# A change to a kernel

A Trainium2 kernel in raw Bass. Each change is traced through the code before it is run; then its result is given, and at the end why.

## The inputs

From the reference program:

~~~python
kernel_name = 'mk_gnn_preln_d2_gnn_r16_6123b6'
~~~

The reference program's inputs, by name, type and shape:

~~~text
x: float32 [3125, 256]
src: int32 [100000]
dst: int32 [100000]
edge_weight: float32 [100000]
L0_gnn_W1: float32 [256, 256]
L0_gnn_b1: float32 [256]
L0_gnn_g1: float32 [256]
L0_gnn_be1: float32 [256]
L0_gnn_W2: float32 [256, 256]
L0_gnn_b2: float32 [256]
L0_gnn_g2: float32 [256]
L0_gnn_be2: float32 [256]
L0_gnn_Wp: float32 [256, 256]
L0_gnn_bp: float32 [256]
L1_gnn_W1: float32 [256, 512]
L1_gnn_attn_l1: float32 [8, 64]
L1_gnn_attn_r1: float32 [8, 64]
L1_gnn_W2: float32 [512, 256]
L1_gnn_attn_l2: float32 [1, 256]
L1_gnn_attn_r2: float32 [1, 256]
~~~

## The kernel

This version passes the check below. Parts that the changes do not touch are left out, as marked.

~~~python
from contextlib import ExitStack
import concourse.bass as bass
from concourse import mybir
F32 = mybir.dt.float32
I32 = mybir.dt.int32
BF16 = mybir.dt.bfloat16
F8 = mybir.dt.float8e4
ALU = mybir.AluOpType
ACT = mybir.ActivationFunctionType
AX = mybir.AxisListType.X
P = 128
N = 3125
NB = 25
NP = NB * P
LAST = N - (NB - 1) * P
E = 100000
CH = 256
# ... lines 18 to 20 left out
JH = J // 2
EH = P * JH
NS = E // CH + NB
# ... lines 24 to 27 left out
BIG = 1.0e30
EPS = 1e-5
SPLIT = 13
# ... lines 31 to 36 stand in the diff
SB = 16
NSL = 13
SL0 = 8
# ... lines 40 to 56 left out
        self.sem, self.n, self.at = sem, 0, {}
    def inc(self, name=None):
        self.n += 1
        if name is not None:
            self.at[name] = self.n
        return self.sem, 1
    def last(self):
        return self.sem, self.n
# ... lines 65 to 74 left out
for b_ in ORDER:
    i_ = 0 if b_ == NB - 1 else b_ // 4
# ... lines 77 to 101 left out
for i_, g_ in enumerate(g_ for g_ in range(NG) if g_ not in OWN):
# ... lines 103 to 116 left out
for i_ in range(6):
    JOBS.setdefault(9 + 4 * i_, []).append(("fold", i_))
    JOBS.setdefault(49 + 4 * i_, []).append(("count", i_))
for i_ in range(3):
    JOBS.setdefault(33 + 4 * i_, []).append(("neg", i_))
for i_ in range(6):
    JOBS.setdefault(113 + i_, []).append(("turned", i_ // 3, i_ % 3))
for i_ in range(2):
# ... lines 125 to 131 left out
def program(nc, x, src, dst, ew, w1, b1, g1, be1, w2, b2, g2, be2, wp, bp,
            gw1, al1, ar1, gw2, al2, ar2, out):
    ctx = ExitStack()
    with ctx:
        def sb(name, shape, dt=F32):
            return ctx.enter_context(nc.sbuf_tensor(name, shape, dt))
        def sem(name):
            return ctx.enter_context(nc.semaphore(name))
# ... lines 140 to 156 left out
        a4 = sb("a4", [P, 2080])
        a5 = sb("a5", [P, 1792])
        src_n = sb("src_n", [P, J], I32)
        dst_n = sb("dst_n", [P, J], I32)
        mid = sb("mid", [P, 2 * J + 2048])
# ... lines 162 to 168 stand in the diff
        at_end = sb("at_end", [4, P], I32)
        wts = sb("wts", [P, 4384])
        w1s, w2s, wps = (wts[:, 512 * i:512 * (i + 1)].rearrange("p (k n) -> p k n", k=2) for i in range(3))
# ... lines 172 to 174 left out
        iota = sb("iota", [P, P])
# ... lines 176 to 183 left out
        pidx = sb("pidx", [P, 1])
        kidx = sb("kidx", [P, 1])
        small = sb("small", [P, 512])
# ... lines 187 to 193 stand in the diff
        mv = sb("mv", [P, NB, 2])
        rstd = sb("rstd", [P, NB])
        nmr = sb("nmr", [P, NB])
        nmu = sb("nmu", [P, NB])
        mhalf = sb("mhalf", [P, 1])
        mzero = sb("mzero", [P, 1])
        elr = sb("elr", [P, NB, 16])
        den = sb("den", [P, NB, 8])
        sidx = sb("sidx", [P, NB], I32)
# ... lines 203 to 207 left out
        bnd = sb("bnd", [1, 3], I32)
        bsrc = sb("bsrc", [P, NB])
        bcol = sb("bcol", [P, 8])
        bmax = sb("bmax", [8, 1])
        tbl = sb("tbl", [P, 3, 200], BF16)
        ps = ctx.enter_context(nc.psum_tensor("ps", [P, 8 * 512], F32))
# ... lines 214 to 219 stand in the diff
        def bc(ap, shape):
            return ap.to_broadcast(shape)
        def col(ap, w):
            return bc(ap.rearrange("p (k o) -> p k o", o=1), [P, ap.shape[1], w])
        def every(ap, n):
            return bc(ap.rearrange("p (o d) -> p o d", o=1), [P, n, ap.shape[1]])
# ... lines 226 to 229 left out
        hb = oh[:, :, :, :].rearrange("p a b c -> p a (b c)")
# ... lines 231 to 234 left out
        last = a3[0:1, 5500:5500 + 3 * P].bitcast(I32)
# ... lines 236 to 270 left out
        sti = a6[:, 1564:1564 + J].bitcast(I32)
        trb = [a4[:, o:o + 448].bitcast(BF16).rearrange("p (g e) -> p g e", e=P) for o in (0, 448)]
        rows2f = a6[:, 0:3072]
        rows2 = rows2f.bitcast(I32).rearrange("p (k u w) -> p k u w", k=4, u=2)
        rf2 = a4[:, 896:1920].rearrange("p (k w) -> p k w", k=4)
        ytw, ytf = a6[:, 0:256], a6[:, 256:512]
        temp = a1[:, 0:TB, :]
        obb = a1f[:, TB * D:TB * D + 2560].bitcast(BF16).rearrange("p (u n) -> p u n", u=2)
        obo = a1f[:, TB * D + 2560:TB * D + 3840].bitcast(F8).rearrange("p (u n) -> p u n", u=2)
# ... lines 280 to 285 stand in the diff
        etmp = a3[:, 0:4096].rearrange("p (u n) -> p u n", n=512)
        feat2 = a0[:, 0:NB * (D + 1)].rearrange("p (b w) -> p b w", w=D + 1)
        mpiece = [a0[:, 6425:6425 + PC], a0[:, 6425 + PC:6425 + 2 * PC], a3[:, 0:PC]]
        msmall = a4[:, 0:HX]
# ... lines 290 to 293 left out
        src2 = a1f[:, 2100:2100 + J].bitcast(I32)
# ... lines 295 to 308 left out
        def ysl(slot, K=2):
# ... lines 310 to 325 left out
        ot_in = {H: [sem(f"ot{H}_in{u}") for u in range(OT[H])] for H in (8, 1)}
        bnd_in, bsrc_in = sem("bnd_in"), sem("bsrc_in")
        gh_in = [sem(f"gh_in{r}") for r in range(NR)]
        ex_in = [sem(f"ex_in{q}") for q in range(8)]
        out_done = sem("out_done")
        consts = sem("consts")
# ... lines 332 to 337 left out
        hist_mm = sem("hist_mm")
        pe_turn, act_y = sem("pe_turn"), sem("act_y")
# ... lines 340 to 351 stand in the diff
        SCALED = {}
        for number_, steps_ in ((1, CONV1), (2, CONV2)):
            for t_ in sorted(steps_):
# ... lines 355 to 367 stand in the diff
                e.wait_ge(*V.last())
                e.tensor_copy(small[:, 32:32 + NB], smalli[:, 32:32 + NB]).then_inc(*V.inc())
                e.wait_ge(*V.last())
                e.tensor_tensor(small[:, 64:64 + NB], small[:, 32:32 + NB], ioc[:, 0:NB], ALU.add).then_inc(*V.inc())
                cmp = small[:, 128:128 + 24 * n].rearrange("p (k b) -> p k b", k=n)
                e.wait_ge(*V.last())
                e.tensor_tensor(cmp, col(sio[:, 0:n], 24), bc(small[:, 65:65 + 24].rearrange("p (o b) -> p o b", o=1), [P, n, 24]),
                                ALU.is_ge).then_inc(*V.inc())
                bs, cs, nbs = (small[:, o + 8 * i:o + 8 * i + n] for i in range(3))
# ... lines 377 to 379 left out
                e.tensor_scalar(nbs, bs, -128.0, None, ALU.mult).then_inc(*V.inc())
                e.tensor_tensor(cs, sio[:, 0:n], bs, ALU.subtract).then_inc(*V.inc())
                e.wait_ge(*V.last())
                e.tensor_scalar(cs, cs, float(top - 1), None, ALU.min).then_inc(*V.inc())
                e.wait_ge(*V.last())
                e.tensor_copy(smalli[:, ci:ci + n], cs).then_inc(*V.inc(name))
            def fold(g, at, k, i, n, c, H):
                e.wait_ge(*V.last())
                e.tensor_tensor(ftmp[:, 0:n], g[:, k, 0:n], at[:, i, :], ALU.mult).then_inc(*V.inc())
                e.wait_ge(*V.last())
                e.tensor_reduce(g[:, k, c:c + H], ftmp[:, 0:n].rearrange("p (h d) -> p h d", h=H), AX, ALU.add).then_inc(*V.inc())
# ... lines 391 to 444 left out
            e.tensor_copy(at_end[:, :], bank(4)[0:4, 2 * P:3 * P]).then_inc(*V.inc("regs"))
# ... lines 446 to 495 left out
            def job(name):
# ... lines 497 to 554 left out
                elif kind == "neg":
# ... lines 556 to 559 left out
                    elif name[1] == 1:
                        e.wait_ge(*V.last())
                        e.tensor_scalar(negh[:, :], negh[:, :], BIG, -BIG, ALU.mult, ALU.add).then_inc(*V.inc())
                        e.tensor_scalar(negt[:, :], negt[:, :], BIG, -BIG, ALU.mult, ALU.add).then_inc(*V.inc())
                    else:
# ... lines 565 to 567 left out
                        for c in (0, JH):
                            e.tensor_tensor_scan(firstm[:, c:c + JH], negh[:, c:c + JH], negh[:, c:c + JH], 0.0, ALU.add, ALU.min).then_inc(*V.inc())
                            e.tensor_tensor_scan(lastm[:, c:c + JH][:, ::-1], negt[:, c:c + JH][:, ::-1], negt[:, c:c + JH][:, ::-1], 0.0,
                                                 ALU.add, ALU.min).then_inc(*V.inc("row ends"))
                elif kind == "pas":
                    e.wait_ge(pe_prep, PREP["pas"])
                    e.tensor_copy(pas[:, :, :], mp[1][0:8, :].rearrange("p (w n) -> p w n", w=2)).then_inc(*V.inc("pas"))
                    e.memset(cte[:, 0:1], -BIG).then_inc(*V.inc("ends"))
                elif kind == "count":
                    if name[1] == 0:
                        e.wait_ge(*V.last())
                        e.memset(cnt, 0.0).then_inc(*V.inc())
                        e.tensor_scalar(small[:, 32:32 + NB], ioc[:, 0:NB], float(P), -0.5, ALU.mult, ALU.add).then_inc(*V.inc("thresholds"))
                    for b in (1 + 2 * name[1], 2 + 2 * name[1]):
                        e.wait_ge(*V.last())
                        e.tensor_scalar(junk1, dst_n[:, :], float(P * b), None, ALU.is_lt, ALU.add, accum_out=small[:, b:b + 1]).then_inc(*V.inc())
                elif kind == "counts":
                    e.wait_ge(counts_act, NB - SPLIT)
                    e.wait_ge(*V.last())
                    e.tensor_scalar(small[:, SPLIT:NB], small[:, 64 + SPLIT:64 + NB], float(J), 0.5, ALU.add, ALU.mult).then_inc(*V.inc("counts"))
                elif kind == "plan":
# ... lines 589 to 594 stand in the diff
                    if part == 0:
                        if w == 0:
                            e.wait_ge(src_in, 48)
# ... lines 598 to 601 left out
                        e.tensor_scalar(sti, src_n[:, :], (127, 7)[w], None, (ALU.bitwise_and, ALU.arith_shift_right)[w]).then_inc(*V.inc())
                        e.wait_ge(*V.last())
                        e.tensor_copy(o, sti).then_inc(*V.inc(("parts", w)))
                    else:
# ... lines 606 to 608 left out
                        for g in range(g0, g1_):
                            m = min(P, J - P * g)
                            e.tensor_copy(trb[w][0:m, g, :], mp[1][0:m, P * (g - g0):P * (g - g0 + 1)]).then_inc(*V.inc(name))
# ... lines 612 to 614 left out
                elif kind == "srci":
                    e.wait_ge(pe_prep, PREP[name])
                    e.tensor_copy(srci[:, name[1], :], mp[1][:, :]).then_inc(*V.inc(name))
                elif kind == "rf2 dst":
                    e.wait_ge(*V.last())
                    for i in range(4):
                        e.tensor_scalar(rf2[:, i, :].rearrange("p (u w) -> p u w", u=2), rows2[:, i, :, P:2 * P],
# ... lines 622 to 632 stand in the diff
                h = hb[:, o % 4, :]
                if name == "stats":
                    e.wait_ge(pe_product, NB * (number - 1) + o + 1)
# ... lines 636 to 640 left out
                elif name == "gelu":
                    e.wait_ge(scaled, SCALED[number, "stats", o])
                    e.scalar_tensor_tensor(out=h, in0=h, scalar=nmu[:, b:b + 1], in1=vec[:, ib + 1, :], op0=ALU.add, op1=ALU.mult).then_inc(*V.inc())
                    e.wait_ge(*V.last())
                    e.scalar_tensor_tensor(out=h, in0=h, scalar=rstd[:, b:b + 1], in1=vec[:, ib + 2, :],
                                           op0=ALU.mult, op1=ALU.add).then_inc(*V.inc(("h", number, o)))
# ... lines 647 to 723 left out
            def tables(H, el_sb, r):
# ... lines 725 to 734 left out
                e.wait_ge(*V.last())
                e.tensor_copy(tv[2], r).then_inc(*V.inc(("look", H)))
            def found(H, i, to):
# ... lines 738 to 744 stand in the diff
            def border():
                t = a0[:, 9800:10000].rearrange("p (h b) -> p h b", h=8)
                e.tensor_tensor(t, elr[:, :, 0:8].rearrange("p b h -> p h b"), bc(bsrc[:, :].rearrange("p (o b) -> p o b", o=1), [P, 8, NB]),
# ... lines 748 to 750 left out
            def er_sweeps(pause):
# ... lines 752 to 764 left out
                e.tensor_reduce(bmax[:, :], mp[0][0:8, 384:512], AX, ALU.max).then_inc(*V.inc())
                e.tensor_tensor_scan(cte[:, 1:2 * P + 1], pas[:, 0, :], mp[0][0:8, 0:2 * P], -BIG, ALU.add, ALU.max).then_inc(*V.inc("er ct"))
# ... lines 767 to 769 left out
                e.scalar_tensor_tensor(out=bmax[:, :], in0=bmax[:, :], scalar=0.2, in1=bmax[:, :], op0=ALU.mult, op1=ALU.max).then_inc(*V.inc())
# ... lines 771 to 782 left out
            def leaky(u, c0, c1):
# ... lines 784 to 829 left out
            def first_half():
# ... lines 831 to 844 left out
                for i in range(LOOKS_A):
                    g, q, m, _ = LOOKUPS[8][i]
# ... lines 847 to 849 left out
                    else:
                        for _ in steps:
                            pass
                        found(8, i, small[:, 400:432].rearrange("p (t h) -> p t h", h=8))
                        e.wait_ge(*V.last())
                        n = JH - j0
                        e.tensor_copy(elv[:, 8 * j0:8 * JH], small[:, 400:400 + 8 * n]).then_inc(*V.inc())
                        e.tensor_tensor(ers[1][:, 0:8 * (m - n)], ers[1][:, 0:8 * (m - n)], small[:, 400 + 8 * n:400 + 8 * m], ALU.add).then_inc(*V.inc())
# ... lines 858 to 860 left out
                        next(steps, None)
                for _ in leaky(0, 292, JH):
# ... lines 863 to 870 stand in the diff
                n = (i - LOOKS_A) % 4
                t = foundb[(i - LOOKS_A) // 4 % 2]
                found(8, i, t[:, 32 * n:32 * n + 8 * m].rearrange("p (t h) -> p t h", h=8))
                if n == 3 or i == len(LOOKUPS[8]) - 1:
                    to = 16 * g + q + m - JH
                    w = 32 * n + 8 * m
                    o = ers[1][:, 8 * to - w:8 * to]
                    e.wait_ge(*V.last())
                    e.tensor_tensor(o, o, t[:, 0:w], ALU.add).then_inc(*V.inc())
                    found_to[0] = to
# ... lines 881 to 892 left out
            def source_block(g):
                m = min(16, J - 16 * g)
                e.tensor_tensor(ohh2[SRC_AT[g]][:, 0:m, :], every(iotab[:, 0:NB], m), col(hib2[:, 16 * g:16 * g + m], NB), ALU.is_equal).then_inc(*V.inc())
            def attention2():
# ... lines 897 to 963 left out
                def output(i):
                    u = 4 * (i % 2)
                    b0, n, p = (4 * i, 4, P) if i >= 0 else (NB - 1, 1, SMALL)
                    acc = ps[0:p, 512 * u:512 * (u + n)].rearrange("p (j w) -> p j w", j=n)
# ... lines 968 to 972 left out
                    for j in range(n):
                        b = b0 + j
                        e.scalar_tensor_tensor(out=xres[0:p, b, :], in0=acc[:, j, 0:D], scalar=deg[0:p, b:b + 1], in1=xres[0:p, b, :],
                                               op0=ALU.mult, op1=ALU.add).then_inc(*V.inc(("out", i)))
# ... lines 977 to 993 left out
            first_half()
            for i in AFTER[-1]:
# ... lines 996 to 1013 stand in the diff
                    for i in range(n):
                        e.wait_ge(ex_in[(s + i) % 8], 16 * (s // 8 + 1))
                    e.tensor_copy(exps_ps[:, s % 8:s % 8 + n, :], exb[:, s % 8:s % 8 + n, :]).then_inc(head_ex, 1)
# ... lines 1017 to 1032 stand in the diff
            e.wait_ge(*V.last())
            for name, b in HEADS2:
                u = 2 * (b % 4)
# ... lines 1036 to 1043 left out
                if name == "elu":
                    e.tensor_tensor(blk, blk, col(den[:, b, :], 64), ALU.mult).then_inc(*V.inc())
# ... lines 1046 to 1056 left out
        LOOK = {8: (4, 256), 1: (16, 32)}
        LOOKUPS = {}
        for H, groups in GROUPS.items():
            LOOKUPS[H] = []
            for g in groups:
                jn = min(16, J - 16 * g)
                for q in range(0, jn, LOOK[H][0]):
                    LOOKUPS[H].append((g, q, min(LOOK[H][0], jn - q), q + LOOK[H][0] >= jn))
        LOOK0 = {8: 0, 1: len(LOOKUPS[8])}
        SEAT = {H: {g_: k_ for k_, g_ in enumerate(groups)} for H, groups in GROUPS.items()}
        LOOKS_A = sum(16 * g + q < JH for g, q, _, _ in LOOKUPS[8])
        ER_AT = 6
# ... lines 1069 to 1078 stand in the diff
            own = Steps(act_own)
            junk_a = yt[:, :, :].rearrange("p u n -> p (u n)")
            sgn = small[:, 208:208 + NSL]
            e.wait_ge(consts, NCONST)
            e.wait_ge(pe_prep, PREP["bcast chunks 2"])
            for k in range(1, NSL, 2):
                e.activation(junk_a[:, 0:N1], pbig[2][:, 0:N1], ACT.Sign, bias=sioh[:, k:k + 1], scale=-1.0, accum_out=sgn[:, k:k + 1]).then_inc(*own.inc())
                e.wait_ge(*own.last())
                e.activation(smalli[:, k:k + 1], sgn[:, k:k + 1], ACT.Copy, bias=N1 / 2, scale=0.5).then_inc(act_chunks, 1)
                e.activation(small[:, 128 + k:129 + k], sgn[:, k:k + 1], ACT.Copy, bias=N1 / 2, scale=0.5).then_inc(act_chunks, 1)
            e.wait_ge(x_in[0], 16)
            for b in range(NB):
                if b == 12:
                    e.wait_ge(x_in[1], 32)
                e.wait_ge(*own.last())
                e.activation(junk_a[:, 0:D], xres[:, b, :], ACT.Copy, accum_out=mv[:, b, 0:1]).then_inc(*own.inc())
            e.wait_ge(*own.last())
            e.activation(nmu[:, :], mv[:, :, 0], ACT.Copy, scale=-1.0 / D).then_inc(act_stat, 1)
            e.wait_ge(act_stat, 1)
            for b in range(NB):
                if b:
                    e.wait_ge(act_stat, b + 1)
                e.activation(junk_a[:, 0:D], xres[:, b, :], ACT.Square, bias=nmu[:, b:b + 1], accum_out=mv[:, b, 1:2]).then_inc(act_stat, 1)
# ... lines 1102 to 1111 left out
            ends = e.alloc_register("pair_end")
# ... lines 1113 to 1130 left out
            for number, steps in ((1, CONV1), (2, CONV2)):
                for t in range(max(steps) + 1):
# ... lines 1133 to 1145 left out
                    for name, o in steps[t]:
# ... lines 1147 to 1164 left out
                        elif name == "keep":
# ... lines 1166 to 1171 left out
                            e.activation(staged[:, u, :].rearrange("p (h w) -> p h w", w=65)[:, :, 0:64],
                                         bank(7).rearrange("p (h w) -> p h w", w=64), ACT.Copy).then_inc(act_keep, 1)
                    if number == 1:
                        for name in JOBS.get(t, ()):
                            if name[0] == "count":
                                if name[1] == 0:
                                    e.wait_ge(*V("thresholds"))
                                for b in (SPLIT + 2 * name[1], SPLIT + 2 * name[1] + 1):
                                    if b > SPLIT:
                                        e.wait_ge(counts_act, b - SPLIT)
                                    e.activation(junk_act, dst_n[:, :], ACT.Sign, bias=small[:, 32 + b:33 + b], scale=-1.0,
                                                 accum_out=small[:, 64 + b:65 + b]).then_inc(counts_act, 1)
            def exps(u):
                hf = JH * 4
# ... lines 1186 to 1205 stand in the diff
                    u = 2 * (b % 4)
                    e.wait_ge(*V("elu", b))
# ... lines 1208 to 1212 left out
                elif name == "keep":
                    pb = bank(PB3[b % 4])
                    e.wait_ge(pe_heads2, b + 1)
                    e.activation(feat2[:, b, 0:D], pb[:, 0:D], ACT.Copy).then_inc(act_heads2, 1)
                    e.activation(elr[:, b, 0:2], pb[:, D:D + 2], ACT.Copy).then_inc(act_heads2, 1)
            def node_row(k):
                w = min(512, NP - 512 * k)
                e.wait_ge(rows2_mm, 2 * NTH2[k] - 1)
                e.activation(rows_d[0][:, 512 * k:512 * k + w], bank(4 * (k % 2))[:, 0:w], ACT.Copy).then_inc(act_rows, 1)
            node_row(6)
            for t, (i, hi) in enumerate(TILES2):
# ... lines 1224 to 1227 left out
                e.activation(c, c, ACT.Exp, bias=els[:, 1, hi:hi + 1]).then_inc(act_coef, 1)
        def tensor(e):
# ... lines 1230 to 1269 left out
            for s in range(S):
# ... lines 1271 to 1290 left out
                e.matmul(ps[:, bass.ds(c, W2)].rearrange("p (k d) -> p k d", k=2), lo, mvr[:, b % RB, g, 2:4, :, z], start=False, stop=True,
                         skip_group_check=True)
                e.matmul(ps[:, bass.ds(c, WC)], lo, mvr[:, b % RB, g, 0, :, z], start=False, stop=True, skip_group_check=True)
                e.matmul(ps[:, bass.ds(c, WC)], lo, mvr[:, b % RB, g, 1, :, z], start=False, stop=True,
                         skip_group_check=True).then_inc(slot_done, 1)
# ... lines 1296 to 1299 left out
            def dense(number, t):
# ... lines 1301 to 1314 left out
                acc = [bank(2 * (i % 2) + f) for f in range(2)]
# ... lines 1316 to 1319 left out
                for f in range(2):
                    m = e.matmul(acc[f].rearrange("p (x d) -> p x d", x=8), X[:, hi, P * f:P * (f + 1)], a, start=(hi == 0), stop=end,
                                 skip_group_check=True)
# ... lines 1323 to 1419 left out
            e.matmul(mp[0][:, 0:NB], ones[:, :], deg[:, :], start=True, stop=True).then_inc(pe_prep, 1)
            e.matmul(mp[0][:, 32:32 + NB], upper[:, :], deg[:, :], start=True, stop=True).then_inc(pe_prep, 1)
# ... lines 1422 to 1429 left out
            def look(H, i):
                W = H * NB
                per, stride = LOOK[H]
                g, q, m, _ = LOOKUPS[H][i]
# ... lines 1434 to 1440 stand in the diff
                    e.wait_ge(*V("look", H))
# ... lines 1442 to 1448 stand in the diff
                        e.matmul(pp[:, k, 0:W], ot[0:100, 16 * P + P * c:16 * P + P * (c + 1)], nbf[0:100, (q + k) % 4, :], start=True, stop=False)
                    for z in range(3):
                        t = e.matmul(pp[:, k, 0:W], ot[:, (q + k) * P:(q + k + 1) * P], tbl[:, z, 0:W], start=(H == 1 and z == 0), stop=(z == 2))
                t.then_inc(pe_look, 1)
            def carry(u):
                e.wait_ge(V.sem, V.at["max col", u])
                for w in range(2):
                    t = e.transpose(mp[0][0:8, P * w:P * (w + 1)], heads(fvs)[:, 0 if w else JH - 1, :], ident[:, :])
# ... lines 1457 to 1463 left out
            def first_half():
                for i in range(LOOKS_A):
                    look(8, i)
                    if i == MARK["er col"] + 2:
# ... lines 1468 to 1470 left out
                        e.transpose(mp[0][0:8, 384:512], bcol[:, :], ident[:, :]).then_inc(pe_carry, 1)
# ... lines 1472 to 1482 left out
            def attention2():
# ... lines 1484 to 1501 left out
                for t, (i, hi) in enumerate(TILES2):
# ... lines 1503 to 1510 left out
                    for j in range(4 if i >= 0 else 1):
                        p = P if i >= 0 else SMALL
# ... lines 1513 to 1528 stand in the diff
                if s == MARK["max col", 1]:
# ... lines 1530 to 1536 stand in the diff
                    e.wait_ge(act_y, TURN[3, name, b] - 1)
                    turn(3, name, b, etmp[:, 2 * (b % 4), :], 4, tp[b % 2])
                elif name == "product":
# ... lines 1540 to 1545 left out
        def gpsimd(e):
            own = Steps(pool_own)
            e.iota(iota[:, :], [[1, P]], base=0, channel_multiplier=0, allow_small_or_imprecise_dtypes=True).then_inc(consts, 1)
            e.iota(iotab[:, :], [[1, P]], base=0, channel_multiplier=0, allow_small_or_imprecise_dtypes=True).then_inc(consts, 1)
# ... lines 1550 to 1566 stand in the diff
            e.memset(ends[:, 1:2], 5000).then_inc(consts, 1)
            e.tensor_scalar(sioh[:, :], sio[:, :], 0.5, None, ALU.add).then_inc(consts, 1)
            e.wait_ge(tab_in, 64)
            for k in range(NSL):
                e.wait_ge(*((act_chunks, k + 1) if k % 2 else V("slot chunks", k)))
                e.indirect_dma_start(out=srows[:, k, :], out_offset=None, in_=tab_d,
                                     in_offset=bass.IndirectOffsetOnAxis(ap=smalli[:, k:k + 1], axis=0)).then_inc(srows_in[k >= SL0], 16)
            def scale(b, mark, n=1):
                r, m, q = (t[:, b:b + n] for t in (rstd, nmu, nmr))
                e.wait_ge(*mark)
                e.tensor_scalar(r, mv[:, b:b + n, 1], EPS, None, ALU.add).then_inc(*own.inc())
                e.tensor_scalar(m, mv[:, b:b + n, 0], -1.0, None, ALU.mult).then_inc(*own.inc())
                e.wait_ge(*own.last())
                e.tensor_tensor(r, r, bc(mhalf[:, :], [P, n]), ALU.pow).then_inc(*own.inc())
                e.wait_ge(*own.last())
                e.tensor_tensor(q, m, r, ALU.mult).then_inc(scaled, 1)
            for b in range(0, NB, GRP):
                r, m, q = (t[:, b:b + GRP] for t in (rstd, nmu, nmr))
                e.wait_ge(act_stat, b + GRP + 1)
                e.tensor_scalar(r, mv[:, b:b + GRP, 1], 1.0 / D, EPS, ALU.mult, ALU.add).then_inc(*own.inc())
                e.wait_ge(*own.last())
                e.tensor_tensor(r, r, bc(mhalf[:, :], [P, GRP]), ALU.pow).then_inc(*own.inc())
                e.wait_ge(*own.last())
                e.tensor_tensor(q, m, r, ALU.mult).then_inc(scaled, 1)
            for t in range(max(CONV1) + 1):
# ... lines 1592 to 1594 left out
                for name in JOBS.get(t, ()):
                    if name == "gather rows2":
                        e.wait_ge(*V("plan2"))
                        e.wait_ge(*V("turned", 1, 2))
                        for k in range(4):
                            e.indirect_dma_start(out=rows2f[:, 768 * k:768 * (k + 1)].bitcast(I32), out_offset=None,
                                                 in_=tab_d.rearrange("(c u) w -> c (u w)", u=2),
                                                 in_offset=bass.IndirectOffsetOnAxis(ap=smalli[:, 67 + k:68 + k], axis=0)).then_inc(rows2_in, 16)
# ... lines 1603 to 1614 left out
            e.wait_ge(*V("look", 8))
            for u in range(4):
                e.wait_ge(st_out[u], 16 * len(range(u, NB, 4)))
            def gather_heads(s):
                r = s % NR
                if s >= NR:
                    e.wait_ge(head_mm, s - NR + 1)
                for k in range(2):
                    e.indirect_dma_start(out=hrows[2 * r + k], out_offset=None, in_=t2,
                                         in_offset=bass.IndirectOffsetOnAxis(ap=srci[:, k, s:s + 1], axis=0)).then_inc(gh_in[r], 16)
# ... lines 1625 to 1633 stand in the diff
            e.wait_ge(*V("mxn clear"))
            for k in ROWS2:
                for b in blocks_of(k):
                    e.indirect_dma_start(out=mxn[:, b:b + 1], out_offset=None, in_=mx_d, in_offset=bass.IndirectOffsetOnAxis(ap=sidx[:, b:b + 1], axis=0),
                                         bounds_check=EP - 1, oob_is_err=False).then_inc(mxn_in[k], 16)
        def sync(e):
            chunk_regs = [e.alloc_register(f"sc{i}") for i in range(4)]
# ... lines 1641 to 1747 left out
            for t in range(max(CONV2) + 2):
# ... lines 1749 to 1760 left out
                for name, o in CONV2.get(t - 1, ()):
# ... lines 1762 to 1768 left out
            AHEAD = max(k for k, i in enumerate(LAST_OF[8]) if i <= AFTER[-1][-1]) + OT[8]
            slot_of = {i: s for s, l in AFTER.items() for i in l}
# ... lines 1771 to 1777 stand in the diff
                for i, (xx, y) in enumerate(((0, hf), (hf, JH * 8))):
                    e.wait_ge(act_exp, 2 * u + i + 1)
                    e.dma_start(exd[:, xx:y], fvs[:, xx:y]).then_inc(exs_out, 16)
            e.wait_ge(*V("look", 8))
# ... lines 1782 to 1785 left out
            for g in range(3, LOOKS_A // 4 + 3):
# ... lines 1787 to 1791 left out
            for s in range(NS):
                q = s % 8
                if s >= 8 and s % 4 == 0:
                    e.wait_ge(head_ex, s // 4 - 1)
                if s % 4 == 0:
                    e.load(chunk_regs, cr[s // P:s // P + 1, s % P:s % P + 4])
                for g in later.get(s, ()):
                    one_hots_back(8, g)
                if s == written:
# ... lines 1801 to 1803 left out
                c = e.snap(chunk_regs[s % 4], min_val=0, max_val=NC - 1)
                e.dma_start(exb[:, q, :], ex_d[bass.ds(c, 1), :, :].rearrange("o p f -> (o p) f")).then_inc(ex_in[q], 16)
# ... lines 1806 to 1811 stand in the diff
                if q >= NPC:
                    e.wait_ge(*V("coefficient", NB * (i + 1) + 5 * k + 4 - 5 * NPC))
                e.dma_start(mpiece[q % NPC].rearrange("p (x n) -> p x n", x=8),
                            mt_d[8 * i:8 * (i + 1), :, 320 * k:320 * (k + 1)].rearrange("x p n -> p x n")).then_inc(mpiece_in[q % NPC], 16)
            e.wait_ge(head_mm, NS)
            for g in range(3):
                one_hots_back(1, g)
            e.wait_ge(*V("look", 1))
# ... lines 1820 to 1865 left out
~~~

## The check

Each version is built for the chip and then run in the instruction-level simulator with its race detector on. The run must end, and the outputs must be finite and agree with the reference within bounds. A version can fail by a data race, a semaphore race, a deadlock, NaN or inf, wrong values, a read of memory that it has not written, or a refusal by the build. The simulator fills memory that was never written with NaN and refuses most reads of bytes that still belong to an earlier tile.

## Change 1, to the kernel above

~~~diff
--- before.py
+++ after.py
@@ -31,6 +31,9 @@
 GRP = 5
 NR = 10
 W1 = 520
+RO = 10
+S0 = 178
+RUNS = 2 * NB
 OT = {8: 3, 1: 4}
 WIN = 4
 S = 1568
@@ -162,7 +165,11 @@
         negh, negt = mid[:, 0:J], mid[:, J:2 * J]
         ndl = mid[:, 2 * J:2 * J + 1024].rearrange("p (u n) -> p u n", u=2)
         srci = mid[:, 2 * J + 1024:].bitcast(I32).rearrange("p (u n) -> p u n", u=2)
-        br = sb("br", [4, P], I32)
+        acc_at = sb("acc_at", [4, P], I32)
+        acc_lim = sb("acc_lim", [4, P], I32)
+        run_endf = sb("run_endf", [1, 64])
+        run_end = sb("run_end", [1, 64], I32)
+        slot_no = sb("slot_no", [4, P])
         cr = sb("cr", [4, P], I32)
         at_tab = sb("at_tab", [NSL, P], I32)
         at_free = sb("at_free", [NSL, 16], I32)
@@ -187,7 +194,6 @@
         smalli = sb("smalli", [P, 80], I32)
         ends = sb("ends", [1, 2], I32)
         oh = sb("oh", [P, 4, 2, P])
-        oht = sb("oht", [P, 2, P])
         exb = sb("exb", [P, 8, 16])
         yt = sb("yt", [P, 2, 512])
         stat = sb("stat", [P, NB, 6])
@@ -214,6 +220,8 @@
         def bank(i):
             return ps[:, 512 * i:512 * (i + 1)]
         pbig = [ps[:, 1024 * i:1024 * (i + 1)] for i in range(3)]
+        def run_sum(r):
+            return pbig[(r + 1) % 2].rearrange("p (u w) -> p u w", u=2)[:, :, 0:W1 // 2]
         tp = [bank(4), bank(5)]
         mp = [bank(6), bank(7)]
         banks = tp + mp
@@ -280,6 +288,8 @@
         staged = a4[:, 0:2080].rearrange("p (u n) -> p u n", n=520)
         hpair = [a3[:, 2 * W1 * i:2 * W1 * (i + 1)] for i in range(6)] + [wts[:, 2 * W1 * i:2 * W1 * (i + 1)] for i in range(4)]
         hrows = [t[:, W1 * k:W1 * (k + 1)] for t in hpair for k in range(2)]
+        run_no = small[0:4, 128:256]
+        ohs = [oh[:, i, :, :] for i in range(4)] + [a4[:, 544 + 256 * i:800 + 256 * i].rearrange("p (k n) -> p k n", k=2) for i in range(RO - 4)]
         foundb = [t.rearrange("p b w -> p (b w)")[:, 0:128] for t in (stat[:, :, :], den[:, :, :])]
         acc1 = a0[:, :]
         a13 = acc1.rearrange("p (b h w) -> p b h w", h=8, w=65)
@@ -340,12 +350,13 @@
         pe_product, pe_project, pe_features, pe_heads2 = (sem(n) for n in ("pe_product", "pe_project", "pe_features", "pe_heads2"))
         act_gelu, act_norm, act_keep, act_exp = (sem(n) for n in ("act_gelu", "act_norm", "act_keep", "act_exp"))
         pe_look, pe_carry = sem("pe_look"), sem("pe_carry")
-        head_oh, head_mm, head_add, head_mul, head_ex = (sem(n) for n in ("head_oh", "head_mm", "head_add", "head_mul", "head_ex"))
+        head_oh, head_mm, head_mul, head_ex = (sem(n) for n in ("head_oh", "head_mm", "head_mul", "head_ex"))
+        acc_ready, acc_out = sem("acc_ready"), sem("acc_out")
         act_elu, act_heads2 = sem("act_elu"), sem("act_heads2")
-        pool_clear, pool_own = sem("pool_clear"), sem("pool_own")
+        pool_own = sem("pool_own")
         act_own = sem("act_own")
         V = Steps(sem("vector_step"))
-        NCONST = 17
+        NCONST = 18
         NACC = [3 if i == 0 else 2 for i in range(DG)]
         def acc_count(number, i):
             return (number - 1) * sum(NACC) + sum(NACC[:i])
@@ -355,13 +366,7 @@
                 for name_, o_ in steps_[t_]:
                     if name_ in ("stats", "residual"):
                         SCALED[number_, name_, o_] = NB // GRP + len(SCALED) + 1
-        def block_of(e, regs, s, table):
-            if s % 4 == 0:
-                k = s // P
-                e.load(regs, table[k:k + 1, s % P:s % P + 4])
-            return e.snap(regs[s % 4], min_val=0, max_val=NB - 1)
         def vector(e):
-            regs = [e.alloc_register(f"vb{i}") for i in range(4)]
             def plan(sh, n, top, o, ci, name):
                 e.wait_ge(*V.last())
                 e.tensor_scalar(smalli[:, 32:32 + NB], smalli[:, 0:NB], sh, None, ALU.arith_shift_right).then_inc(*V.inc())
@@ -589,6 +594,12 @@
                     e.wait_ge(pe_prep, PREP["counts"])
                     e.tensor_copy(smalli[:, 0:NB], mp[1][:, 0:NB]).then_inc(*V.inc("counted"))
                     plan(8, 4, NC, 336, 67, "plan2")
+                    e.tensor_scalar(run_endf[:, 0:NB - 1], small[0:1, 65:64 + NB], float(S0), None, ALU.min).then_inc(*V.inc())
+                    e.tensor_copy(run_endf[:, NB:2 * NB - 1], small[0:1, 65:64 + NB]).then_inc(*V.inc())
+                    e.memset(run_endf[:, NB - 1:NB], float(S0)).then_inc(*V.inc())
+                    e.memset(run_endf[:, 2 * NB - 1:64], float(NS)).then_inc(*V.inc())
+                    e.wait_ge(*V.last())
+                    e.tensor_copy(run_end[:, :], run_endf[:, :]).then_inc(*V.inc("run ends"))
                 elif kind == "turned":
                     w, part = name[1:]
                     o = (slo, shi)[w]
@@ -622,11 +633,17 @@
                                         small[:, 352 + i:353 + i], None, ALU.add).then_inc(*V.inc("rf2 dst"))
                 elif kind == "ndl":
                     e.wait_ge(pe_prep, PREP[name])
-                    e.tensor_scalar(ndl[:, name[1], :], mp[1][:, :], -1.0, None, ALU.mult).then_inc(*V.inc(name))
+                    e.tensor_copy(ndl[:, name[1], :], mp[1][:, :]).then_inc(*V.inc(name))
                 elif kind == "slots2":
                     e.wait_ge(pe_prep, PREP["slots2"])
-                    e.tensor_copy(br[:, :], mp[1][0:4, 0:P]).then_inc(*V.inc())
+                    e.tensor_scalar(run_no[:, :], slot_no[:, :], float(S0), float(NB), ALU.is_ge, ALU.mult).then_inc(*V.inc())
+                    e.wait_ge(*V.last())
+                    e.scalar_tensor_tensor(out=run_no[:, :], in0=run_no[:, :], scalar=1.0, in1=mp[1][0:4, 0:P], op0=ALU.add, op1=ALU.add).then_inc(*V.inc())
                     e.tensor_copy(cr[:, :], mp[1][0:4, P:2 * P]).then_inc(*V.inc("slots2"))
+                    e.wait_ge(*V.last())
+                    e.tensor_copy(acc_lim[:, :], run_no[:, :]).then_inc(*V.inc())
+                    e.wait_ge(*V.last())
+                    e.tensor_scalar(acc_at[:, :], acc_lim[:, :], 1, 10, ALU.bitwise_and, ALU.arith_shift_left).then_inc(*V.inc("run table"))
             def conv(number, name, o):
                 ib = 3 * (number - 1)
                 b = ORDER[o]
@@ -738,7 +755,7 @@
                 W = H * NB
                 per, stride = LOOK[H]
                 g, q, m, _ = LOOKUPS[H][i]
-                pp = pbig[i % 3 if H == 1 else RING["look", i][0]][:, 0:per * stride].rearrange("p (t w) -> p t w", w=stride)
+                pp = pbig[i % 3 if H == 1 else RING[i][0]][:, 0:per * stride].rearrange("p (t w) -> p t w", w=stride)
                 e.wait_ge(pe_look, LOOK0[H] + i + 1)
                 e.tensor_reduce(to, pp[:, 0:m, 0:W].rearrange("p t (h d) -> p t h d", d=NB), AX, ALU.max).then_inc(*V.inc(("found", H, i)))
             heads = lambda t: t.rearrange("p (j h) -> p j h", h=8)
@@ -863,8 +880,6 @@
                     pass
                 for _ in largest(0, lambda: ()):
                     pass
-                e.wait_ge(*V.last())
-                e.memset(acc1[:, 0:3136], 0.0).then_inc(*V.inc("acc clear"))
             found_to = [0]
             def found_b(i):
                 g, q, m, _ = LOOKUPS[8][i]
@@ -996,18 +1011,12 @@
                 found_b(i)
             steps = second_half()
             e.wait_ge(*V.last())
-            e.wait_ge(pool_clear, 2)
-            def add_heads(s):
-                e.wait_ge(head_mm, s + 1)
-                if s:
-                    e.wait_ge(head_add, s)
-                else:
-                    e.wait_ge(*V("acc clear"))
-                b = block_of(e, regs, s, br)
-                d = acc1[:, bass.ds(b * W1, W1)].rearrange("p (u w) -> p u w", u=2)
-                e.tensor_tensor(d, d, pbig[RING["slot", s][0]].rearrange("p (u w) -> p u w", u=2)[:, :, 0:260], ALU.add).then_inc(head_add, 1)
             for s in range(NS):
-                r = s % NR
+                r, so = s % NR, s % RO
+                if s >= RO:
+                    e.wait_ge(head_mm, s - RO + 1)
+                for k in range(2):
+                    e.tensor_scalar(ohs[so][:, k, :], iota[:, :], ndl[:, k, s:s + 1], None, ALU.is_equal).then_inc(head_oh, 1)
                 e.wait_ge(gh_in[r], 32 * (s // NR + 1))
                 if s % 4 == 0:
                     n = min(4, NS - s)
@@ -1017,16 +1026,12 @@
                     e.wait_ge(head_ex, s // 4 + 1)
                 bv = hpair[r].rearrange("p (h d) -> p h d", h=16)
                 e.tensor_tensor(bv, bv, col(exps_ps[:, s % 8, :], 65), ALU.mult).then_inc(head_mul, 1)
-                if s >= 2:
-                    add_heads(s - 2)
-                    for i in AFTER.get(s - 2, ()):
-                        found_b(i)
+                for i in AFTER.get(s - LOOK_LAG, ()):
+                    found_b(i)
                 SLOT[0] = s
                 for _ in range(2 if s < max(AFTER) else 4):
                     next(steps, None)
-            add_heads(NS - 2)
-            add_heads(NS - 1)
-            e.wait_ge(head_add, NS)
+            e.wait_ge(acc_out, RUNS)
             e.tensor_scalar(den[:, :, :], a13[:, :, :, 64], 1e-30, None, ALU.max).then_inc(*V.inc())
             e.wait_ge(*V.last())
             e.reciprocal(den[:, :, :], den[:, :, :]).then_inc(*V.inc())
@@ -1069,10 +1074,12 @@
         AFTER = {}
         for i_ in range(LOOKS_A, len(LOOKUPS[8])):
             AFTER.setdefault(-1 if i_ < LOOKS_A + 9 else int((i_ - LOOKS_A - 9) * 1.85), []).append(i_)
-        uses = [("look", i_) for i_ in range(LOOKS_A)] + [("look", i_) for i_ in AFTER[-1]]
-        for s_ in range(NS):
-            uses += [("slot", s_)] + [("look", i_) for i_ in AFTER.get(s_, ())]
-        RING = {use: (n_ % 3, uses[n_ - 3] if n_ >= 3 else None) for n_, use in enumerate(uses)}
+        LOOK_LAG = 3
+        RING = {}
+        for i_ in range(len(LOOKUPS[8])):
+            u_ = i_ % 3 if i_ < LOOKS_A + len(AFTER[-1]) else 2
+            before_ = [k_ for k_ in range(i_) if RING[k_][0] == u_]
+            RING[i_] = (u_, before_[-1] if before_ else None)
         MARK, SLOT = {}, [-1]
         PEC = {name_: n_ + 1 for n_, name_ in enumerate(["er", "er in", ("max", 0), ("max in", 0), ("max", 1), ("max in", 1), "max2", "max2 in"])}
         def scalar(e):
@@ -1186,20 +1193,29 @@
                 for i, (xx, y) in enumerate(((0, hf), (hf, JH * 8))):
                     e.wait_ge(*V("less max", u, i))
                     e.activation(fvs[:, xx:y], fvs[:, xx:y], ACT.Exp).then_inc(act_exp, 1)
+            def prepare(r):
+                phase, b = divmod(r, NB)
+                i = acc1[:, W1 * b:W1 * (b + 1)].rearrange("p (u w) -> p u w", u=2) if phase else bc(mzero[:, :].rearrange("p (a b) -> p a b", a=1), [P, 2, W1 // 2])
+                e.activation(run_sum(r), i, ACT.Copy).then_inc(acc_ready, 1)
             exps(0)
-            for s in range(NS):
-                so = s % 4
-                for k in range(2):
-                    if s >= 4:
-                        e.wait_ge(head_mm, s - 3)
-                    elif s == 0 and k == 0:
-                        e.wait_ge(*V("slots2"))
-                    if s or k:
-                        e.wait_ge(head_oh, 2 * s + k)
-                    e.activation(oht[:, k, :], iota[:, :], ACT.Abs, bias=ndl[:, k, s:s + 1]).then_inc(*own.inc())
-                    e.wait_ge(*own.last())
-                    e.activation(oh[:, so, k, :], oht[:, k, :], ACT.Relu, bias=1.0, scale=-1.0).then_inc(head_oh, 1)
-                if s == MARK["less max", 1] + 4:
+            e.wait_ge(*V("run ends"))
+            for i in AFTER[-1][-3:]:
+                e.wait_ge(*V("found", 8, i))
+            prepare(0)
+            prepare(1)
+            run_regs = [e.alloc_register(f"run_end{i}") for i in range(4)]
+            run_at = e.alloc_register("run_at")
+            for r in range(RUNS):
+                if r % 4 == 0:
+                    e.load(run_regs, run_end[0:1, r:r + 4])
+                e.reg_alu(run_at, run_regs[r % 4], 1, ALU.max)
+                e.wait_ge(head_mm, run_at)
+                b = r % NB
+                e.activation(acc1[:, W1 * b:W1 * (b + 1)].rearrange("p (u w) -> p u w", u=2), run_sum(r), ACT.Copy).then_inc(acc_out, 1)
+                if r + 2 < RUNS:
+                    e.wait_ge(acc_out, r + 1)
+                    prepare(r + 2)
+                if r == NB - 1:
                     exps(1)
             for name, b in HEADS2:
                 if name == "elu":
@@ -1434,7 +1450,7 @@
                 k = SEAT[H][g]
                 u = k % OT[H]
                 nbf = small[:, 0:2 * W].bitcast(BF16).rearrange("p (t w) -> p t w", t=4)
-                b, before = (i % 3, ("look", i - 3) if i >= 3 else None) if H == 1 else RING["look", i]
+                b, before = (i % 3, i - 3 if i >= 3 else None) if H == 1 else RING[i]
                 pp = pbig[b][:, 0:per * stride].rearrange("p (t w) -> p t w", w=stride)
                 ot = ots[H][u]
                 if i == 0:
@@ -1442,7 +1458,7 @@
                 if q == 0:
                     e.wait_ge(ot_in[H][u], 16 * (k // OT[H] + 1))
                 if before is not None:
-                    e.wait_ge(*(V("found", H, before[1]) if before[0] == "look" else (head_add, before[1] + 1)))
+                    e.wait_ge(*V("found", H, before))
                 for k in range(m):
                     c = (q + k) // 4
                     if H == 8:
@@ -1513,16 +1529,28 @@
                         m = e.matmul(bank(u + j)[0:p, 0:D + 1], coef[t % R2][:, P * j:P * j + p], feat2[:, hi, :], start=(hi == 0), stop=(hi == NB - 1))
                     m.then_inc(coef_mm, 1)
             first_half()
+            e.wait_ge(*V("run table"))
+            col_regs = []
+            lim_regs = [e.alloc_register(f"acc_lim{n}") for n in range(4)]
+            lim = e.alloc_register("acc_lim")
             for s in range(NS):
-                r, so = s % NR, s % 4
-                b, before = RING["slot", s]
+                r, so = s % NR, s % RO
+                k0, w0 = divmod(s, P)
+                if s % 4 == 0:
+                    for g in col_regs:
+                        e.free_register(g)
+                    col_regs = [e.alloc_register(f"acc_at{s}_{n}") for n in range(4)]
+                    e.load(col_regs, acc_at[k0:k0 + 1, w0:w0 + 4])
+                    e.load(lim_regs, acc_lim[k0:k0 + 1, w0:w0 + 4])
+                e.reg_alu(lim, lim_regs[s % 4], 1, ALU.max)
+                e.wait_ge(acc_ready, lim)
                 e.wait_ge(head_oh, 2 * s + 2)
                 e.wait_ge(head_mul, s + 1)
-                e.wait_ge(*(V("found", 8, before[1]) if before[0] == "look" else (head_add, before[1] + 1)))
+                c = e.snap(col_regs[s % 4], donate=True, min_val=0, max_val=1024)
                 for u in range(2):
                     for k in range(2):
-                        t = e.matmul(pbig[b][:, 512 * u:512 * u + 260], oh[:, so, k, :], hrows[2 * r + k][:, 260 * u:260 * (u + 1)],
-                                     start=(k == 0), stop=(k == 1))
+                        t = e.matmul(ps[:, 512 * u:512 * u + 2048][:, bass.ds(c, 260)], ohs[so][:, k, :], hrows[2 * r + k][:, 260 * u:260 * (u + 1)],
+                                     start=False, stop=True, skip_group_check=True)
                 t.then_inc(head_mm, 1)
                 for i in AFTER.get(s, ()):
                     look(8, i)
@@ -1530,7 +1558,7 @@
                     carry(1)
                 if s == MARK["max ct", 1]:
                     carry_in(1)
-            e.wait_ge(head_add, NS)
+            e.wait_ge(acc_out, RUNS)
             for name, b in HEADS2:
                 if name == "turn":
                     e.wait_ge(*V("elu2", b))
@@ -1550,17 +1578,18 @@
             e.iota(ioc[:, :], [[1, 32]], base=0, channel_multiplier=0, allow_small_or_imprecise_dtypes=True).then_inc(consts, 1)
             e.iota(sio[:, :], [[P, NSL]], base=0, channel_multiplier=1, allow_small_or_imprecise_dtypes=True).then_inc(consts, 1)
             e.iota(wio[:, :], [[2 * P, 4]], base=2, channel_multiplier=2, allow_small_or_imprecise_dtypes=True).then_inc(consts, 1)
+            e.iota(slot_no[:, :], [[1, P]], base=0, channel_multiplier=P, allow_small_or_imprecise_dtypes=True).then_inc(consts, 1)
             e.iota(count1, [[1, N1]], base=1, channel_multiplier=0, allow_small_or_imprecise_dtypes=True).then_inc(consts, 1)
             e.iota(pidx[:, :], [[1, 1]], base=0, channel_multiplier=1, allow_small_or_imprecise_dtypes=True).then_inc(consts, 1)
             e.memset(mhalf[:, :], -0.5).then_inc(consts, 1)
             e.memset(mzero[:, :], 0.0).then_inc(consts, 1)
             e.memset(ident[:, :], 0.0).then_inc(consts, 1)
-            e.wait_ge(consts, 10)
+            e.wait_ge(consts, 11)
             e.affine_select(out=ident[:, :], in_=ident[:, :], compare_op=ALU.not_equal, fill=1.0, base=0,
                             pattern=[[-1, P]], channel_multiplier=1).then_inc(consts, 1)
             e.memset(ones[:, :], 1.0).then_inc(consts, 1)
             e.memset(upper[:, :], 0.0).then_inc(consts, 1)
-            e.wait_ge(consts, 13)
+            e.wait_ge(consts, 14)
             e.affine_select(out=upper[:, :], in_=upper[:, :], compare_op=ALU.is_ge, fill=1.0, base=0,
                             pattern=[[-1, P]], channel_multiplier=1).then_inc(consts, 1)
             e.memset(ends[:, 0:1], -1).then_inc(consts, 1)
@@ -1625,9 +1654,6 @@
             e.wait_ge(*V("cin", 0))
             for s in range(NR):
                 gather_heads(s)
-            e.memset(acc1[:, 3136:6400], 0.0).then_inc(pool_clear, 1)
-            e.wait_ge(*V("leaky", 0))
-            e.memset(acc1[:, 6400:], 0.0).then_inc(pool_clear, 1)
             for s in range(NR, NS):
                 gather_heads(s)
             e.wait_ge(mx_out, 16)
@@ -1771,7 +1797,7 @@
             later = {}
             for g in range(AHEAD + 1, len(LAST_OF[8])):
                 later.setdefault(slot_of[LAST_OF[8][g - OT[8]]] + 10, []).append(g)
-            written = min(MARK["less max", 1] + 12, 192)
+            written = S0 + 8
             def numerators(u):
                 exd = ex_d.rearrange("c p f -> (c p f)")[EH * 8 * u:EH * 8 * (u + 1)].rearrange("(p n) -> p n", p=P)
                 hf = JH * 4
@@ -1806,6 +1832,7 @@
             natural(src2, src, src2_in)
             for u in range(4):
                 e.wait_ge(st_out[u], 16 * len(range(u, NB, 4)))
+            e.wait_ge(head_mm, NS)
             e.dma_start(msmall, mt_d[NHEX - 1, :, :]).then_inc(msmall_in, 16)
             def mpiece_load(q):
                 i, k = divmod(q, 5)
~~~

### Trace

1. The diff, hunk by hunk.
- Constants: RO=10, S0=178, RUNS=50.
- SBUF: `br` and `oht` go; `acc_at`, `acc_lim`, `run_endf`, `run_end`, `slot_no` come.
- `run_sum(r)` is a view of `pbig[(r+1)%2]`, banks 0-3. `run_no` lies in `small[0:4,128:256]`. `ohs` is four tiles of `oh` and six of `a4[544:2080]`.
- Semaphores: `head_add` and `pool_clear` go, `acc_ready` and `acc_out` come; NCONST is 18. `block_of` and the vector registers go.
- Vector: `run_end` table, positive `ndl`, run table, one-hots by `is_equal`, look lag 3; clears and adds are removed.
- RING: in-loop looks all on `pbig[2]`.
- Scalar: `prepare`, copy out, `exps(1)` after run 24.
- PE: dynamic column, `start=False`, accumulation over a run.
- Pool: iota `slot_no`, waits 11 and 14, clears removed. Sync: `written`=186, an added `head_mm` wait before `msmall`.

2. Constants. Before the first `affine_select` the increments are iota, iotab, ioc, sio, wio, slot_no, count1, pidx, mhalf, mzero, ident: 11. Then select 12, ones 13, upper 14, select 15, two ends 17, sioh 18. All three numbers match.

3. Space. Removed: 512+1024 bytes. Added: 512+512+256+256+512 = 2048. Net growth is 512 bytes per partition; the total cannot be formed from the printed lines.

4. Run ends. `small[64+b]` is (edges before block b >> 8) + b, the first slot of block b. So `small[65:89]` gives the ends of blocks 0..23. `run_endf` 0..23 is min(end,178), 24 is 178, 25..48 the ends, 49..63 is 415. Every element is written before the copy, and `V.last()` precedes it. NS = 390+25 = 415, matching last chunk 390 plus block 24. The scalar loads at r=48 read 48..51, inside 64.

5. Run table. `slot_no` is 128k+j. `run_no` = block + 1 + 25·(s≥178), thus r+1 for run r. `acc_at` = (r+1 & 1)<<10, and `run_sum(r)` uses `pbig[(r+1)%2]`: r=0 gives column 1024 and `pbig[1]`, which agree. The `scalar_tensor_tensor` has one PSUM tensor input and one in SBUF, which is legal. Could overwriting `small[0:4,128:256]` hurt? The printed users are `cmp`, the sign sums and the chunk positions of the first plan; all belong to planning stages. The job order is left out, so this is not settled further, but `run_no` is itself copied to `acc_lim` at once, before `look` tables fill `small[:,0:400]`.

6. PE addressing. The base slice is `512u:512u+2048`; c ≤ 1024, plus 260, stays inside 2048. A write touches 260 columns of one bank. The view of `run_sum` has stride 512 and 260 columns, so both bank halves match.

7. Does `start=False` over ScalarE data add or overwrite? The Trainium skill's PSUM page says ScalarE writes leave has_written alone, and a nonzero seed is safe only where the bit is set. Phase 0 seeds with `mzero`, so both behaviours give the product. An H=8 look issues `start=True` for each k at stride 256, so the second k of a bank clears the first's bits: columns 0..255 end clear, and the first run slot overwrites them over zero, then sets them. Phase 1 seeds `acc1`. By then 178 slots, about ten blocks of roughly 17 slots, have used both parities and both u. All of columns 0..259 in banks 0-3 have set bits. Does any later `start=True` touch banks 0-3 before the end? In-loop looks have `u_`=2, banks 4-5, and carries use `mp`, banks 6-7. The bits stay set; seeds are added to.

8. Bank ordering. `prepare(0)` and `prepare(1)` follow the found of looks 104, 105, 106, which cover all three ring banks. Run r is copied out after `head_mm` ≥ its end. `prepare(r+2)` waits `acc_out` ≥ r+1, then writes the same pair. PE enters run r only at `acc_ready` ≥ r+1. Middle trip r=12: end 178 in phase 0, no slots, zeros are copied to `acc1` block 12. At r=23, `prepare(25)` reads block 0, written at r=0 and covered by the wait of 24. Last: r=49 waits `head_mm` 415. ScalarE and PE are on opposite pairs or ordered; no collision.

9. Removed clears of `acc1`. Phase 0 writes every one of 25 blocks, so phase 1 reads only written bytes. Old contents: the first scalar write follows `head_mm`≥1, hence `head_mul`≥1, hence the vector's whole first half. The second of the removed Pool clears had waited for "leaky 0", an earlier vector step.

10. `ohs` in `a4`. The staged rows there leave by DMA; Pool waits `st_out` before gathering. Vector writes `ohs[4]` at s=4 after waiting `gh_in` at s=0, so the order is transitive. Reuse at s waits `head_mm` ≥ s-9, which covers slot s-10. `msmall` now waits for `head_mm` NS. The last tile ends at 544+1536 = 2080, exact. `is_equal` needs exact integers; `ndl` comes from integer fp32 values, as `srci` does.

11. Looks. LOOKUPS[8] has 196 entries, LOOKS_A is 98, and looks 107..195 follow slots 0..162. Look 107 waits found 104, the previous user of `pbig[2]`. Look i then waits found(i-1), which vector does three slots after look i-1. Can that cycle? Vector at t+3 needs `head_mm` ≥ t-6 and a gather needing the same; PE has already finished slot t. It proceeds. The last found is at s=165.

12. The phase boundary. At r=24 scalar has prepared 27 runs, then waits "less max" 1. PE at slot 178 needs about 36 and stalls. Vector may pass until `head_mm` 178 allows s=187, but exponent loads stop before 186, so s=184 (needing 187) stalls; steps run through s=183. The max and carry of half 1 must be issued by PE at slots ≤177. From s=165 on, four steps run per slot, leaving twelve slots, about 48 steps, before 178. The old bound `min(MARK+12,192)` is compatible with this. The body of `second_half` is left out, so the exact marks cannot be computed. Loads below s=186 need chunks ≤186, while half 1 starts at edge 50048, chunk 195: no premature read.

13. Registers. `snap(..., donate=True)` takes each of four fresh registers, freed at the next group. How a donated register is freed is not shown. The limits go through `reg_alu` and are waited on raw.

14. Weighing. No certain fault appears. The riskiest new access is the phase 1 accumulation onto ScalarE's nonzero seed; it is closed by phase 0's matmuls in both pairs together with `u_ = ... else 2`. The residual risk is a deadlock at slot 178 if a half-1 carry mark falls past 177, and then builder handling of registers. The forecast is a pass.

Verdict before the run: it passes the check (chance of passing: 77 in 100).

### Result

The version deadlocked.

~~~text
DeadlockException: Deadlock detected!
simulate(): machine quiescent with 50 timeline(s) still parked — deadlock:
  core 0 I-2504: parked on SemWait { wait: SyncWait { sync_type: semaphore, id: 202, ant_name: Some("pe_look"), wait_mode: sem_ge_imm, wait_value: Some(102), wait_reg: None }, receive_overhead_ns: 7 }
  core 0 I-26663: parked on SemWait { wait: SyncWait { sync_type: semaphore, id: 214, ant_name: Some("vector_step"), wait_mode: sem_ge_imm, wait_value: Some(1338), wait_reg: None }, receive_overhead_ns: 29 }
[cut]
~~~

## Trying a fix

The first line is VectorE in `found(8, 101)`: with `LOOK0[8]` = 0 it waits `pe_look` for i + 1 = 102. Looks 98 to 106 are `AFTER[-1]` and were meant to be found once, before the slot loop. The change replaced the guarded `if s >= 2:` by an unguarded `AFTER.get(s - LOOK_LAG, ())`. At s = 2 the key is -1, so `found_b` is traced again for 98 to 106, and `V.at["found", 8, 98]` is overwritten by a step inside the slot loop. TensorE's look 101 takes its bank after look 98, so it waits for that later step, while VectorE waits for look 101: a cycle. The 1338 in the second line is likely such a renumbered step; the message is cut. A repair must keep key -1 out of the loop. A guard there also prevents adding those looks twice into `ers[1]`, which changing the waits would not.

~~~diff
--- before.py
+++ after.py
@@ -1027,6 +1027,7 @@
                 bv = hpair[r].rearrange("p (h d) -> p h d", h=16)
                 e.tensor_tensor(bv, bv, col(exps_ps[:, s % 8, :], 65), ALU.mult).then_inc(head_mul, 1)
-                for i in AFTER.get(s - LOOK_LAG, ()):
-                    found_b(i)
+                if s >= LOOK_LAG:
+                    for i in AFTER.get(s - LOOK_LAG, ()):
+                        found_b(i)
                 SLOT[0] = s
                 for _ in range(2 if s < max(AFTER) else 4):
~~~

Each look is now found once, so the waits of `look` and of ScalarE before `prepare(0)` name the steps ahead of the slot loop. Looks from 107 on keep their lag of three slots, and the last is found at s = 165. No space changes. What the first fault may hide is the phase boundary: if a half 1 carry mark falls past slot 177, slot 178 stalls against `exps(1)`. Those marks rest on left-out lines, so some risk remains. Chance of passing: 77 in 100.

The patched version passed the check.

The run confirms that with the guard the program ends with correct values in the simulator; it was not run on a chip. The carry marks that rest on left-out lines caused no stall. The patch cures the fault and gives up no overlap. One reading is inexact: "adding those looks twice". The repeated finds would make a second addition only at the places of looks 98 to 105, and they would add what the banks hold by then: looks 101 to 106 reuse the banks of looks 98 to 103. The repeated find of 106 only writes its place in `foundb` again, which is added at look 109. No other printed lookup of `AFTER` in a slot loop reaches key -1.

## Why change 1 failed

The deciding rule comes from the code: `self.at[name] = self.n` keeps one count per name, so a step name recorded again moves every wait traced later on it. Before the change, `if s >= 2:` kept the smallest key at 0, and the names stayed single. The wait values are part of the program, so by the code a chip would hang too (not run).

The trace in hindsight. Step 11 went wrong. It said "Look 107 waits found 104" and tested "Can that cycle?" only for looks 107..195, with their slots counted from 0. It never evaluated the lagged key for the first three trips, where it is -3, -2 and -1. The printed `AFTER.setdefault(-1 if i_ < LOOKS_A + 9 ...)` shows that -1 is a real key, and the diff shows the lost guard.

Step 8 rested on the same assumption: `prepare(0)` waits on found 104..106, whose counts had also moved to s=2. Step 14's "No certain fault appears" is therefore false. Its residual deadlock at slot 178 is not the reported one, and the patched version keeps that code and passes in the simulator. Step 12 also misdates a change of pace: `range(2 if s < max(AFTER) else 4)` gives four steps from s=162, the largest key, not from s=165, which leaves sixteen slots before 178. This has no part in the failure. The recounts in steps 2, 3, 4 and 6 hold.

To carry over. When a lag is changed in a lookup by `s - lag` and a guard goes with it, evaluate the key for the first trips against every key in the table, sentinel -1 included. Check too whether a step name recorded twice moves the waits that use it.
